# A change to a kernel

A Trainium2 kernel in Tile. Each change is traced through the code before it is run; then its result is given, and at the end why.

## The inputs

The reference program's inputs, by name, type and shape:

~~~text
x: float32 [3125, 256]
src: int32 [50000]
dst: int32 [50000]
edge_attr_64: float32 [50000, 64]
edge_type_16: int32 [50000]
edge_weight: float32 [50000]
edge_weight1: float32 [50000, 1]
node_type_100: int32 [3125]
node_vec1: float32 [3125, 1]
L0_gnn_weight: float32 [16, 256, 256]
L0_ffn_router_w: float32 [8, 256]
L0_ffn_w1: float32 [8, 256, 256]
L0_ffn_b1: float32 [8, 256]
L0_ffn_w2: float32 [8, 256, 256]
L0_ffn_b2: float32 [8, 256]
L1_gnn_embed_table: float32 [100, 256]
L1_gnn_W_dist: float32 [64, 256]
L1_gnn_b_dist: float32 [256]
L1_gnn_W_comb: float32 [512, 256]
L1_gnn_b_comb: float32 [256]
L1_ffn_attention_mask: float32 [8, 1, 1, 128]
L1_ffn_wr: float32 [256, 1]
L1_ffn_br: float32 [1]
L1_ffn_w1: float32 [256, 1024]
L1_ffn_b1: float32 [1024]
L1_ffn_w2: float32 [1024, 256]
L1_ffn_b2: float32 [256]
L2_gnn_W_self: float32 [256, 256]
L2_gnn_W_func: float32 [256, 256]
L2_gnn_W_att: float32 [1, 576]
L2_ffn_gate_w: float32 [256, 16]
L2_ffn_gate_b: float32 [16]
L2_ffn_w1: float32 [16, 256, 512]
L2_ffn_b1: float32 [16, 512]
L2_ffn_w2: float32 [16, 512, 256]
L2_ffn_b2: float32 [16, 256]
L2_ffn_gamma: float32 [256]
L2_ffn_beta: float32 [256]
L3_gnn_W_proj: float32 [256, 256]
L3_gnn_b_proj: float32 [256]
L3_gnn_W_l: float32 [256, 256]
L3_gnn_b_l: float32 [256]
L3_gnn_W_r: float32 [256, 256]
L3_gnn_gamma: float32 [256]
L3_gnn_beta: float32 [256]
L3_ffn_gamma: float32 [256]
L3_ffn_beta: float32 [256]
L3_ffn_Wr: float32 [256, 8]
L3_ffn_br: float32 [8]
L3_ffn_W1: float32 [8, 256, 512]
L3_ffn_b1: float32 [8, 512]
L3_ffn_W2: float32 [8, 512, 256]
L3_ffn_b2: float32 [8, 256]
~~~

## The kernel

This version passes the check below. Parts that the changes do not touch are left out, as marked.

~~~python
import math
from contextlib import ExitStack, contextmanager
import concourse.bass as bass
import concourse.tile as tile
from concourse import mybir
from concourse._compat import with_exitstack
from concourse.masks import make_identity
F32 = mybir.dt.float32
BF16 = mybir.dt.bfloat16
I32 = mybir.dt.int32
AF = mybir.ActivationFunctionType
OP = mybir.AluOpType
# ... lines 13 to 16 left out
P = 128
N = 3125
NT = 25
NP = NT * P
NV = N - (NT - 1) * P
D = 256
E = 50000
EP = 125
ET = 400
# ... lines 26 to 34 left out
GT = 5
# ... lines 36 to 38 left out
TN = 126
TV = N - (NT - 1) * TN
NX = NT * TN
GN = 6
GC = TN // GN
# ... lines 44 to 46 left out
EPAD = E + NPAD * P
F_SRC, F_CODE, F_NORM, F_DST, F_CUT, F_W0, F_W1, F_EID = range(8)
# ... lines 49 to 69 left out
def tile_gnn_ffn(ctx: ExitStack, tc: tile.TileContext, a: dict, out: bass.AP):
    nc = tc.nc
    per = ctx.enter_context(tc.tile_pool(name="per", bufs=1))
    small = ctx.enter_context(tc.tile_pool(name="small", bufs=2))
    dram = ctx.enter_context(tc.tile_pool(name="dram", bufs=1, space=DRAM))
# ... lines 75 to 77 left out
    def psums(**bufs):
        with tc.tile_pool(name="psum", bufs=1, space=PSUM) as p:
# ... lines 80 to 83 left out
    def ps(tag, shape):
        return banks["pool"].tile(shape, F32, name=tag, tag=tag, bufs=banks["bufs"][tag])
    flip = [0]
    def evac(dst, src):
        flip[0] ^= 1
        if flip[0]:
            nc.scalar.copy(dst, src)
        else:
            nc.vector.tensor_copy(dst, src)
# ... lines 93 to 98 left out
    def gather(dst, table, idx):
        return nc.gpsimd.indirect_dma_start(
            out=dst, out_offset=None, in_=table, in_offset=bass.IndirectOffsetOnAxis(ap=idx, axis=0))
# ... lines 102 to 104 left out
    def scatter(table, idx, src, group):
        st = put(table, idx, src)
        tc.declare_no_dep(st.ins, group=group, reason="each row has one place")
        tc.add_to_no_dep_group(group, st.ins)
    ident = per.tile([P, P], F32, name="ident")
    ones = per.tile([P, P], F32, name="ones")
    upper = per.tile([P, P], F32, name="upper")
    iota_f = per.tile([P, P], F32, name="iota_f")
    iota_p = per.tile([P, 1], F32, name="iota_p")
# ... lines 114 to 120 left out
    has = per.tile([P, NT], F32, name="has")
# ... lines 122 to 130 left out
    def flat(v):
        return v.rearrange("(p t) -> p t", p=EP)
    nc.gpsimd.memset(ones, 1.0)
    make_identity(nc, ident)
    nc.gpsimd.iota(iota_f, pattern=[[1, P]], base=0, channel_multiplier=0,
                   allow_small_or_imprecise_dtypes=True)
    nc.gpsimd.iota(iota_p, pattern=[[0, 1]], base=0, channel_multiplier=1,
                   allow_small_or_imprecise_dtypes=True)
    nc.gpsimd.affine_select(out=upper, in_=ones, compare_op=OP.is_gt, fill=0.0, base=0,
# ... lines 140 to 144 left out
    nc.vector.tensor_single_scalar(valid, iota_p, float(NV), op=OP.is_lt)
    def rsq_steps(s, key, v, n, pool, pre="rs_", bufs=2):
        m = v.shape[0]
        ve = pool.tile([P, n], F32, name=f"{pre}v{n}", bufs=bufs)[:m]
        r = pool.tile([P, n], F32, name=f"{pre}r{n}", bufs=bufs)[:m]
        q = pool.tile([P, n], F32, name=f"{pre}q{n}", bufs=bufs)[:m]
        s[key] = r
        nc.vector.tensor_scalar_add(ve, v, LN_EPS)
        yield
        nc.vector.tensor_scalar(q.bitcast(I32), ve.bitcast(I32), 1, None, op0=OP.arith_shift_right)
        yield
        nc.vector.tensor_scalar(r.bitcast(I32), q.bitcast(I32), -1.0, float(0x5F3759DF), op0=OP.mult, op1=OP.add)
        yield
        for _ in range(3):
            nc.vector.scalar_tensor_tensor(q, r, -0.5, r, op0=OP.mult, op1=OP.mult)
            yield
            nc.vector.tensor_tensor(q, q, ve, op=OP.mult)
            yield
            nc.vector.scalar_tensor_tensor(r, q, 1.5, r, op0=OP.add, op1=OP.mult)
            yield
    def rsqrt(v, n, pool=small, bufs=2):
        s = {}
        for _ in rsq_steps(s, "r", v, n, pool, bufs=bufs):
            pass
        return s["r"]
    def ln(dst, src, n, gamma=None, beta=None):
        m = src.shape[0]
        st = small.tile([P, n, 6], F32, name=f"ln_st{n}")[:m]
        mv = small.tile([P, n, 2], F32, name=f"ln_mv{n}")[:m]
        for t in range(n):
            nc.vector.bn_stats(st[:, t, :], src[:, t, :])
            nc.vector.bn_aggr(mv[:, t, :], st[:, t, :])
        r = rsqrt(mv[:, :, 1], n)
        for t in range(n):
            nc.vector.tensor_scalar(dst[:, t, :], src[:, t, :], mv[:, t, 0:1], r[:, t : t + 1],
# ... lines 180 to 185 left out
    def transpose(dst, src, n, copy=evac):
        for k in range(2):
            pt = ps("tp", [P, n, P])
            for i in range(n):
                nc.tensor.transpose(pt[:, i, :], src[:, i, k * P : (k + 1) * P], ident)
            copy(dst[:, k, :].rearrange("p (i j) -> p i j", j=P), pt)
# ... lines 192 to 196 left out
    def top2_steps(lg, nt, n, pool, comb, res, pre=""):
        h = lg.shape[0]
        io = iota_f[:h, :n].unsqueeze(1).to_broadcast([h, nt, n])
        m = [pool.tile([P, nt], F32, name=f"{pre}t2_m{i}_{nt}")[:h] for i in range(2)]
        oh = [pool.tile([P, nt, n], F32, name=f"{pre}t2_o{i}_{nt}")[:h] for i in range(2)]
        w = pool.tile([P, nt, n], F32, name=f"{pre}t2_w_{nt}")[:h]
        ix = pool.tile([P, nt], F32, name=f"{pre}t2_ix_{nt}")[:h]
        def full(x):
            return x.unsqueeze(2).to_broadcast([h, nt, n])
        for i in range(2):
# ... lines 207 to 214 left out
            nc.vector.tensor_tensor(oh[i], io, full(ix), op=OP.is_equal)
# ... lines 216 to 223 left out
        nc.scalar.activation(d, d, AF.Tanh, scale=0.5)
# ... lines 225 to 236 left out
    def top2(lg, nt, n, pool, comb):
        res = {}
        for _ in top2_steps(lg, nt, n, pool, comb, res):
            pass
        return res["oh"], res["w"]
    rec2 = dram.tile([E + P, 2], F32, name="rec2")
    dsr = dram.tile([EP + 1, ET], F32, name="dsr")
    md = dram.tile([5, EPAD], F32, name="md")
    md2 = dram.tile([3, EPAD], F32, name="md2")
    tab = dram.tile([NX, 2 * D], F32, name="tab")
    ex = dram.tile([NX, 2 * D], F32, name="ex")
    tabr = dram.tile([NX, VW], F32, name="tabr")
    tab2 = dram.tile([NP, ZW], F32, name="tab2")
    xg2, yg2, xg3, yg3 = ([dram.tile([places(n, c) + (k[0] == "x") * 2 * P * (c[1] - c[0]), D], F32, name=f"{k}_{i}") for i, c in enumerate(ch)]
                          for k, n, ch in (("xg2", 16, CH2), ("yg2", 16, CH2), ("xg3", 8, CH3), ("yg3", 8, CH3)))
    def split(pool, dsti, pre):
# ... lines 253 to 256 left out
        nc.vector.tensor_scalar(hii, dsti, 7, None, op0=OP.arith_shift_right)
        nc.vector.tensor_copy(hif, hii)
        nc.vector.tensor_copy(dstf, dsti)
        nc.vector.scalar_tensor_tensor(lof, hif, -128.0, dstf, op0=OP.mult, op1=OP.add)
        return hif, lof, dstf
    def onehots(eb, hif, lof, b):
# ... lines 263 to 265 left out
        nc.vector.tensor_tensor(oh, iota_f[:EP, :32].unsqueeze(1).to_broadcast([EP, BT, 32]),
                                hif[:, s].unsqueeze(2).to_broadcast([EP, BT, 32]), op=OP.is_equal)
        nc.vector.tensor_tensor(ol, iota_f[:EP, :].unsqueeze(1).to_broadcast([EP, BT, P]),
                                lof[:, s].unsqueeze(2).to_broadcast([EP, BT, P]), op=OP.is_equal)
        return oh, ol
    def before_nodes(pool, eb, hif, lof, pre):
# ... lines 272 to 283 left out
        pt = ps("tp", [P, 32])
        nc.tensor.transpose(pt, degr, ident[:32, :32])
        nc.vector.tensor_copy(deg, pt)
        pb = ps("tp", [P, 2, 32])
        nc.tensor.matmul(pb[:, 0, :], upper, deg, start=True, stop=True)
        nc.tensor.matmul(pb[:, 1, :], ones, deg, start=True, stop=True)
        nc.vector.tensor_copy(tot, pb[:, 1, :])
        nc.vector.tensor_tensor_scan(run, ones[:, :32], tot, 0.0, op0=OP.mult, op1=OP.add)
        nc.vector.tensor_sub(run, run, tot)
        nc.vector.tensor_tensor(beg, run, pb[:, 0, :], op=OP.add)
        return beg
    w1st = ctx.enter_context(ExitStack())
    wb = w1st.enter_context(tc.tile_pool(name="wb", bufs=1))
    wrel = wb.tile([P, 2, 16, D], F32, name="w_rel")
    wd = wb.tile([65, D], F32, name="w_d")
    mixI = wb.tile([P, NT], I32, name="mixI")
    startF = wb.tile([P, NT], F32, name="startF")
    unsorted = wb.tile([P, 1], F32, name="unsorted")
    prest = w1st.enter_context(ExitStack())
    pp = prest.enter_context(tc.tile_pool(name="pre", bufs=1))
    pb = prest.enter_context(tc.tile_pool(name="pre2", bufs=2))
    prest.enter_context(psums(tp=2, mm=2))
    dsti = pp.tile([EP, ET], I32, name="dsti")
    nc.sync.dma_start(dsti, flat(a["dst"]))
    d1 = pp.tile([EP, ET], I32, name="fl_d1")
    dn = a["dst"]
# ... lines 310 to 319 stand in the diff
        t = pp.tile([EP, ET], dt, name="e_" + name)
        nc.scalar.dma_start(t, flat(a[name]))
        return t
    srci = edge_in("src", I32)
    typi = edge_in("edge_type_16", I32)
    xs0 = []
    for i in range(5):
        xg = pp.tile([P, 5, D], F32, name=f"n_x{i}")
        t = 5 * i
        m = 5 if i < 4 else 4
        if i == 4:
            nc.gpsimd.memset(xg[:, 4, :], 0.0)
            nc.sync.dma_start(xg[:TV, 4, :], a["x"][(NT - 1) * TN :, :])
        nc.sync.dma_start(xg[:TN, :m], a["x"][t * TN : (t + m) * TN, :].rearrange("(t p) d -> p t d", p=TN))
        xs0.append(xg)
        if i == 0:
            wgt = edge_in("edge_weight", F32)
            norm = edge_in("edge_weight1", F32)
    nc.scalar.dma_start(wd[0:1, :], a["L1_gnn_b_dist"])
    nc.scalar.dma_start(wd[1:65, :], a["L1_gnn_W_dist"])
    eid = pp.tile([EP, ET], F32, name="e_eid")
    nc.gpsimd.iota(eid, pattern=[[1, ET]], base=0, channel_multiplier=ET, allow_small_or_imprecise_dtypes=True)
    none = pp.tile([1, ET], F32, name="e_none")
    nc.gpsimd.memset(none, -1.0)
# ... lines 344 to 367 stand in the diff
    col = pp.tile([P, 4], F32, name="q_col")
    stt = nc.vector.scalar_tensor_tensor
    nc.vector.tensor_scalar(col, iota_f[:, 1:5], float(GC), None, op0=OP.mult)
    nc.vector.tensor_scalar(col, col, iota_p, None, op0=OP.is_le, op1=OP.add, accum_out=fld)
    stt(grp, fld, -float(GC), iota_p, op0=OP.mult, op1=OP.add)
    nc.vector.tensor_scalar(off, fld, float(EPAD), None, op0=OP.mult)
    pf = ps("tp", [P, P])
    nc.tensor.transpose(pf, grp.to_broadcast([P, P]), ident)
    sel = wb.tile([P, R1], F32, name="q_sel")
    nc.vector.tensor_scalar(sel, pf[:, :R1], iota_p, None, op0=OP.is_equal)
    node = wb.tile([P, NT], F32, name="q_node")
# ... lines 379 to 384 stand in the diff
        with tc.tile_pool(name="srt", bufs=1) as ep, tc.tile_pool(name="srt2", bufs=2) as eb, \
                psums(acc=1, mm=2, tp=1):
            room = wrel.rearrange("p k r d -> p (k r d)")[:EP]
            cols = room[:, : 8 * ET].rearrange("p (t q) -> p t q", q=8)
            lower = ep.tile([P, P], F32, name="lower")
            nc.gpsimd.affine_select(out=lower, in_=ones, compare_op=OP.is_gt, fill=0.0, base=0,
                                    pattern=[[-1, P]], channel_multiplier=1)
            for v, q in ((srci, Q_SRC), (typi, Q_TYP), (wgt, Q_W), (norm, Q_W1), (dsti, Q_DST)):
                nc.vector.tensor_copy(cols[:, :, q], v)
            for q in (Q_EW, RW - 1):
                nc.vector.memset(cols[:, :, q], 0.0)
            nc.vector.tensor_copy(cols[:, :, Q_EID], eid)
            a3 = bcast(a["L2_gnn_W_att"][:, 2 * D :], 64, ep, "s_a3")
            hif, lof, dstf = split(ep, dsti, "s_")
            beg = before_nodes(ep, eb, hif, lof, "s_")
            pt = ps("tp", [32, P])
            nc.tensor.transpose(pt, beg, ident)
# ... lines 402 to 404 left out
            cnt = eb.tile([32, P], F32, name="s_cnt")
            nc.tensor.matmul(pc, ident[:32, :32], begr, start=True, stop=False, skip_group_check=True)
            nc.scalar.copy(cnt, pc)
            dstt = a["dst_t"]
            attr = a["edge_attr_64"].rearrange("(p t) d -> p t d", p=EP)
            for b in range(ET // BT):
                s = slice(b * BT, (b + 1) * BT)
                n = BT * EP
                row = eb.tile([P, n], I32, name="s_row")
                nc.sync.dma_start(row, bass.AP(tensor=dstt.tensor, offset=dstt.offset + b * n, ap=[[0, P], [1, n]]))
                rhi = eb.tile([32, n], I32, name="s_rhi", bufs=1)
                nc.vector.tensor_scalar(rhi, row[:32], 7, None, op0=OP.arith_shift_right)
                oht = eb.tile([32, n], F32, name="s_oht", bufs=1)
                nc.vector.tensor_scalar(oht, rhi, iota_p[:32], None, op0=OP.is_equal)
                oh, ol = onehots(eb, hif, lof, b)
                before = eb.tile([EP, 2, BT], F32, name="s_before")
                junk = eb.tile([EP, P], F32, name="s_junk")
                for i in range(BT):
                    j = b * BT + i
                    e = slice(i * EP, (i + 1) * EP)
                    pg = ps("mm", [EP, P])
                    nc.tensor.matmul(pg, oht[:, e], cnt, start=True, stop=True)
                    nc.vector.scalar_tensor_tensor(junk, iota_f[:EP, :], lof[:, j : j + 1], pg, op0=OP.is_equal,
                                                   op1=OP.mult, accum_out=before[:, 0, i : i + 1])
                    nc.vector.scalar_tensor_tensor(junk[:, :EP], row[:EP, e], dstf[:, j : j + 1], lower[:EP, :EP],
                                                   op0=OP.is_equal, op1=OP.mult, accum_out=before[:, 1, i : i + 1])
                    if j < ET - 1:
                        nc.tensor.matmul(pc, oh[:, i, :], ol[:, i, :], start=False, stop=False,
                                         skip_group_check=True)
                        cnt = eb.tile([32, P], F32, name="s_cnt")
                        nc.scalar.copy(cnt, pc)
# ... lines 436 to 441 left out
                nc.vector.tensor_tensor(prod, at, a3[:EP].unsqueeze(1).to_broadcast([EP, BT, 64]), op=OP.mult)
# ... lines 443 to 453 left out
            for v, q in ((srci, Q_SRC), (typi, Q_TYP), (wgt, Q_W), (norm, Q_W1), (dsti, Q_DST), (ews, Q_EW),
                         (eid, Q_EID)):
# ... lines 456 to 458 left out
    dstf = pp.tile([EP, ET], F32, name="e_dstf")
    nc.vector.tensor_copy(dstf, dsti)
    nc.sync.dma_start(dsr[1:, :], dstf)
    nc.sync.dma_start(dsr[:1, :], none)
    nc.sync.dma_start(flat(md[F_DST, :E]), dstf)
    pf = ps("tp", [P, EP])
    nc.tensor.transpose(pf, dstf[:, 0:1].to_broadcast([EP, P]), ident[:EP, :EP])
    first = wb.tile([P, EP], F32, name="first")
    nc.vector.tensor_copy(first, pf)
    class Search:
        def __init__(self, pool, bufs, m, node, begin, pre):
            self.pool, self.bufs, self.m, self.node, self.begin, self.pre = pool, bufs, m, node, begin, pre
            self.row = pool.tile([P, NT], F32, name=pre + "row")
            self.rowi = pool.tile([P, NT], I32, name=pre + "rowi")
            self.rows = {}
        def heads(self, t):
            junk = self.bufs.tile([P, EP], F32, name="q_heads")
            nc.vector.tensor_scalar(junk, first, self.node[:, t : t + 1], None, op0=OP.is_lt, op1=OP.add,
                                    accum_out=self.row[:, t : t + 1])
        def places(self, s):
            row = self.row[:, s]
            nc.vector.tensor_scalar(row, row, 1.0, None, op0=OP.max)
            nc.vector.tensor_copy(self.rowi[:, s], row)
            nc.vector.tensor_scalar(row, row, float(ET), -float(ET), op0=OP.mult, op1=OP.add)
        def fetch(self, t):
            self.rows[t] = self.bufs.tile([P, ET], F32, name="q_rows", bufs=2)
            gather(self.rows[t][: self.m], dsr, self.rowi[: self.m, t : t + 1])
        def count(self, t):
            r = self.rows.pop(t)
            m = self.m
            nc.vector.tensor_scalar(r[:m], r[:m], self.node[:m, t : t + 1], None, op0=OP.is_lt, op1=OP.add,
                                    accum_out=self.begin[:m, t : t + 1])
            nc.vector.tensor_add(self.begin[:m, t : t + 1], self.begin[:m, t : t + 1], self.row[:m, t : t + 1])
    find = Search(wb, wb, GC, node, startF, "q_")
# ... lines 493 to 506 stand in the diff
    nc.vector.tensor_single_scalar(lt, wgt, CUTOFF, op=OP.is_lt)
    nc.vector.tensor_scalar(ci, wgt, 1.0 / (2 * CUTOFF), None, op0=OP.mult)
# ... lines 509 to 537 stand in the diff
            for g in list(gens):
                try:
                    next(g)
                except StopIteration:
                    gens.remove(g)
    def starts(t, n, pf):
        nc.tensor.matmul(pf[:R1, :n], sel[:GC, :], startF[:GC, t : t + n], start=True, stop=True)
        nc.vector.tensor_scalar(mixI[:R1, t : t + n], pf[:R1, :n], off[:R1], None, op0=OP.add)
    def meta_load(t, pool):
        m = pool.tile([R1, P], F32, name="m_m", bufs=2)
        gather(m, words(md), mixI[:R1, t : t + 1])
# ... lines 549 to 577 stand in the diff
            w[name] = dst
            nc.scalar.dma_start(dst, src)
        def rows(m, name):
            k, n = m.shape
# ... lines 582 to 587 stand in the diff
        yield
        w["01"] = pool.tile([P, 8, 2, 256], F32, name="w_01")
        w["02"] = pool.tile([P, 8, 2, 256], F32, name="w_02")
        for e in range(8):
            nc.scalar.dma_start(w["01"][:, e], a["L0_ffn_w1"][e].rearrange("(k p) f -> p k f", p=P))
            yield
            nc.scalar.dma_start(w["02"][:, e], a["L0_ffn_w2"][e].rearrange("(f p) d -> p f d", p=P))
            yield
        loads("c", *rows(a["L1_gnn_W_comb"], "c"))
        yield
        nc.scalar.dma_start(wfa[:, :, :D], a["L2_gnn_W_func"].rearrange("(k p) n -> p k n", p=P))
        loads("bc", pool.tile([P, D], F32, name="w_bc"), same(a["L1_gnn_b_comb"], D))
        loads("wr", pool.tile([P, D], F32, name="w_wr"), same(a["L1_ffn_wr"], D))
        yield
    def first_zeros():
        exv = ex.rearrange("(p r) d -> p (r d)", p=TN)
        for c in range(0, NT * 2 * D, ET):
            nc.sync.dma_start(exv[:, c : c + ET], zero[:TN])
            yield
        nc.sync.dma_start(tab2[NX:, :], zero[: NP - NX, :ZW])
        nc.sync.dma_start(rec2[E:, :], zero[:, :2])
        for f in range(3):
            nc.sync.dma_start(md2[f, E:].rearrange("(p c) -> p c", c=P), zero[:NPAD, :P])
# ... lines 611 to 618 left out
    def beyond(eb, pt):
        with tc.If(nc.values_load(ovf_i[:1, :1], min_val=0, max_val=1) > 0):
            of = eb.tile([8, 1], F32, name="o_of", bufs=1)
            oi = eb.tile([8, 1], I32, name="o_oi", bufs=1)
            nc.vector.tensor_scalar(of, iota_p[:8], float(EPAD), None, op0=OP.mult)
            with tc.For_i(0, -(-E // P), 1):
# ... lines 625 to 634 left out
                gather(m[:5], words(md), oi[:5])
                gather(m2[:3], words(md2), oi[:3])
                nc.tensor.transpose(pt[:, 0, :5], m[:5], ident[:5, :5])
                nc.tensor.transpose(pt[:, 0, 5:8], m2[:3], ident[:3, :3])
                nc.vector.tensor_copy(mt, pt[:, 0, :8])
                nc.vector.tensor_scalar(dst, mt[:, F_DST : F_DST + 1], float(NX - 1), None, op0=OP.min)
                stt(typ, mt[:, F_DST : F_DST + 1], -16.0, mt[:, F_CODE : F_CODE + 1], op0=OP.mult, op1=OP.add)
                nc.vector.tensor_copy(ix[:, 0:1], mt[:, F_SRC : F_SRC + 1])
                nc.vector.tensor_copy(ix[:, 1:2], mt[:, F_EID : F_EID + 1])
                nc.vector.tensor_copy(ix[:, 2:3], dst)
                nc.vector.memset(at1, 1.0)
                gather(xe, tab, ix[:, 0:1])
                gather(at1[:, 1:], a["edge_attr_64"], ix[:, 1:2])
                for k in range(2):
                    nc.tensor.transpose(pt[:, 0, :P], xe[:, k * P : (k + 1) * P], ident)
                    nc.vector.tensor_copy(xt[:, k, :], pt[:, 0, :P])
                nc.vector.memset(msg, 0.0)
                for r in range(16):
                    for k in range(2):
                        nc.tensor.matmul(pt[:, 1, :], xt[:, k, :], wrel[:, k, r, :], start=(k == 0), stop=(k == 1))
                    nc.vector.tensor_scalar(cf, typ, float(r), mt[:, F_W0 : F_W0 + 1], op0=OP.is_equal, op1=OP.mult)
                    stt(msg[:, :D], pt[:, 1, :], cf, msg[:, :D], op0=OP.mult, op1=OP.add)
                f, same = xt[:65, 1, :], xt[:, 0, :]
                nc.tensor.transpose(pt[:65, 0, :P], at1, ident)
                nc.vector.tensor_copy(f, pt[:65, 0, :P])
                nc.tensor.matmul(pt[:, 1, :], f, wd, start=True, stop=True)
                stt(msg[:, D:], pt[:, 1, :], mt[:, F_W1 : F_W1 + 1], xe[:, D:], op0=OP.mult, op1=OP.mult)
                nc.tensor.transpose(pt[:, 0, :P], dst.to_broadcast([P, P]), ident)
                nc.vector.tensor_scalar(same, pt[:, 0, :P], dst, None, op0=OP.is_equal)
                nc.tensor.matmul(pt.rearrange("p i d -> p (i d)"), same, msg, start=True, stop=True)
                gather(xe, ex, ix[:, 2:3])
                nc.vector.tensor_add(xe, xe, pt.rearrange("p i d -> p (i d)"))
                put(ex, ix[:, 2:3], xe)
    def stage_one(late, cp, eb):
# ... lines 669 to 671 left out
        mts, sis, raw = {}, {}, {0: first_meta}
# ... lines 673 to 677 left out
        def meta(t):
            pt = bank()[:, 0, :R1]
            nc.tensor.transpose(pt, raw.pop(t), ident[:R1, :R1])
# ... lines 681 to 685 left out
            c, d, u = mt[:, F_CODE], mt[:, F_DST], mt[:, F_CUT]
            nc.vector.tensor_scalar_add(d, d, -float(TN * t))
            stt(c, c, -16.0 * TN * t, j96, op0=OP.add, op1=OP.subtract)
# ... lines 689 to 704 left out
        nxt = {"g": 0, "f": 0, "s": 0}
        def fetch_rows():
            k = nxt["g"]
            if k < len(wins):
                nxt["g"] += 1
                t, j = wins[k]
                rows[k] = eb.tile([P, 2 * D], F32, name="g", bufs=G_BUFS)
                gather(rows[k], tab, sis[t][:, j : j + 1])
        def fetch_feats():
            k = nxt["f"]
            if k < len(wins):
                nxt["f"] += 1
                t, j = wins[k]
                feats[k] = eb.tile([65, P], F32, name="f", bufs=F_BUFS)
                v = nc.values_load(mixI[j : j + 1, t : t + 1], engines={EN.SP}, min_val=0, max_val=E)
                nc.sync.dma_start(feats[k], a["attr_t"][:, bass.ds(v, P)])
        def build():
            k = nxt["s"]
            if k < len(wins):
                nxt["s"] += 1
# ... lines 725 to 730 left out
                nc.vector.tensor_scalar(s0, iota_f[:, :GW], m[:, F_CODE, j : j + 1], m[:, F_NORM, j : j + 1],
                                        op0=OP.is_equal, op1=OP.mult)
                nc.vector.tensor_scalar(s1, iota_f[:, a : a + m1], m[:, F_DST, j : j + 1], m[:, F_CUT, j : j + 1],
                                        op0=OP.is_equal, op1=OP.mult)
                sums[k] = s0, s1
        cur = {}
        def window(k):
            t, j = wins[k]
            if not second[k]:
                cur["c"] = ps("c0", [P, 2, D])
            pc, g = cur["c"], rows[k]
# ... lines 742 to 756 left out
        def add_up(t, b):
            if b == 0:
                cur["agg"] = ps("agg", [P, D])
            agg, begun = cur["agg"], b > 0
# ... lines 761 to 773 left out
        def weigh(t, i):
            if i == 0:
                cur["f"] = ps("f0", [P, D])
            for r in (2 * i, 2 * i + 1):
                for h in range(2):
                    nc.tensor.matmul(cur["f"][:TN], aT[:, h, r, :], wrel[:, h, r, :], start=(r == 0 and h == 0),
                                     stop=(r == 15 and h == 1))
            if i == 7:
                x = x_of[t // 2][:TN, t % 2, :]
                nc.vector.tensor_add(x, x, cur["f"][:TN])
# ... lines 784 to 794 left out
        def load_e(q, i):
            n = size(q)
            e = e_of[q, i] = eb.tile([P, 2, D], F32, name=f"e{i}", bufs=1)
            nc.sync.dma_start(e[:TN, :n], rows126(ex, 2 * q, n)[:, :, i * D : (i + 1) * D])
        def flip_rows(n, src, dst, k):
            pt = bank().rearrange("p i d -> p (i d)")[:, : n * TN]
            for i in range(n):
                nc.tensor.transpose(pt[:, i * TN : (i + 1) * TN], src[:TN, i, k * P : (k + 1) * P], ident[:TN, :TN])
            nc.scalar.copy(dst[:, k, : n * TN], pt)
        def norm_steps(n, src, pre, put_):
            s = {}
            st = eb.tile([P, 2, 6], F32, name=pre + "st", bufs=1)[:TN]
            mv = eb.tile([P, 2, 2], F32, name=pre + "mv", bufs=1)[:TN]
            for i in range(n):
                nc.vector.bn_stats(st[:, i, :], src[:, i, :])
            for i in range(n):
                nc.vector.bn_aggr(mv[:, i, :], st[:, i, :])
            yield
            for k, _ in enumerate(rsq_steps(s, "r", mv[:, :n, 1], n, eb, pre, 1)):
                if k % 3 == 2:
                    yield
            nm = eb.tile([P, 2], F32, name=pre + "nm", bufs=1)[:TN, :n]
            stt(nm, mv[:, :n, 0], -1.0, s["r"], op0=OP.mult, op1=OP.mult)
            yield
            for i in range(n):
                put_(i, s["r"][:, i : i + 1], nm[:, i : i + 1])
            yield
        xt_of, comb_of = {}, {}
        def route(q):
# ... lines 824 to 828 left out
            yield from norm_steps(n, x, "a_", lambda i, r, b: nc.scalar.activation(
                xn[:, i, :], x[:, i, :], AF.Identity, bias=b, scale=r))
# ... lines 831 to 845 left out
            for k, _ in enumerate(top2_steps(lg[:TN, :n], n, 8, cp, comb[:TN, :n], {})):
# ... lines 847 to 850 left out
            for i in range(n):
                nc.tensor.transpose(pt[:8, i, :], comb[:TN, i, :], ident[:TN, :TN])
# ... lines 853 to 861 left out
        def experts(q):
# ... lines 863 to 865 left out
            for e in range(9):
# ... lines 867 to 869 left out
                if e < 8:
                    h = eb.tile([P, 2, 2 * TN], F32, name="b_h0", bufs=2)
                    for i in range(2):
# ... lines 873 to 876 left out
                        nc.scalar.activation(h[:, i, : n * TN], ph, AF.Gelu,
                                             bias=w["b01"][:, 2 * e + i : 2 * e + i + 1])
                        yield
                if last is not None:
                    for i in range(n):
# ... lines 882 to 885 left out
                        stt(x[:TN, i, :], py, comb_of[q][:TN, i, e - 1 : e], x[:TN, i, :], op0=OP.mult, op1=OP.add)
                        yield
                last = h
        def combine(q):
# ... lines 890 to 895 left out
            steps = norm_steps(n, x, "c_", lambda i, r, b: nc.scalar.activation(
                xn[:, i, :], x[:, i, :], AF.Identity, bias=b, scale=r))
# ... lines 898 to 916 left out
            nc.vector.tensor_tensor(x, x, w["bc"][:TN].unsqueeze(1).to_broadcast([TN, n, D]), op=OP.add)
            yield
            v = eb.tile([P, 2 * VW], F32, name="v", bufs=1)[:TN].rearrange("p (i d) -> p i d", i=2)
            yield from norm_steps(n, x, "c_", lambda i, r, b: nc.scalar.activation(
                v[:, i, V_M:], x[:, i, :], AF.Identity, bias=b, scale=r))
# ... lines 922 to 924 left out
            steps = norm_steps(n, y, "c_", lambda i, r, b: nc.scalar.activation(
                v[:, i, V_N : V_N + D], v[:, i, V_X : V_X + D], AF.Identity, bias=b, scale=r))
            for i in range(n):
                junk = eb.tile([P, D], F32, name="junk", bufs=1)
                t = 2 * q + i
                m = TV if t == NT - 1 else TN
                stt(junk[:m], v[:m, i, V_M:], 1.0, w["wr"][:m], op0=OP.mult, op1=OP.mult,
                    accum_out=wt[:m, t : t + 1])
# ... lines 933 to 948 left out
            nc.sync.dma_start(rows126(tab2, 2 * q, n), z[:TN, :n])
            nc.sync.dma_start(rows126(tabr, 2 * q, n), v[:, :n])
            yield
        class Flow:
            PARTS = ((route, 22, 25), (experts, 32, 56), (combine, 34, 52))
            def __init__(self, q):
                self.q, self.part, self.gen = q, 0, None
# ... lines 956 to 988 left out
        for _ in range(2):
            build()
        for _ in range(F_BUFS):
            fetch_feats()
        for _ in range(G_BUFS):
# ... lines 994 to 1027 left out
        for _ in bg:
            pass
    def background(eb, bank):
        def flatb():
            return bank().rearrange("p i d -> p (i d)")
        def tp(width):
# ... lines 1034 to 1085 left out
        for i in range(2):
# ... lines 1087 to 1091 left out
            for k in range(2):
                junk = eb.tile([P, D], F32, name="w_junk", bufs=1)
# ... lines 1094 to 1157 left out
        nc.tensor.matmul(pk, ones, cum, start=True, stop=True)
# ... lines 1159 to 1161 left out
        nc.vector.tensor_tensor_scan(base, ones, tot, 0.0, op0=OP.mult, op1=OP.add)
# ... lines 1163 to 1166 left out
        nxt = chosen(0)
        for t in range(NT):
            sel, nxt = nxt, (chosen(t + 1) if t + 1 < NT else None)
# ... lines 1170 to 1198 left out
        nxt = both(0)
        yield
        for t0 in range(0, NT, 5):
# ... lines 1202 to 1210 left out
        nc.vector.tensor_single_scalar(has, degR, 0.0, op=OP.is_gt)
# ... lines 1212 to 1247 left out
    with tc.tile_pool(name="late", bufs=1) as late, tc.tile_pool(name="cp", bufs=1) as cp, \
            tc.tile_pool(name="eb", bufs=2) as eb, psums(c0=2, pw=2, agg=1, f0=1, w=2):
# ... lines 1250 to 1271 left out
    with tc.tile_pool(name="f1", bufs=1) as fp, tc.tile_pool(name="f1b", bufs=2) as fb, psums(mm=3, y=3, tp=2):
# ... lines 1273 to 1281 left out
            pt = ps("tp", [P, n])
# ... lines 1283 to 1285 left out
        junk = fp.tile([P, NT], F32, name="f_junk")
# ... lines 1287 to 1290 left out
        nc.vector.tensor_scalar(junk, wtb, 0.0, None, op0=OP.is_ge, op1=OP.add, accum_out=c1)
# ... lines 1292 to 1298 left out
        for sh in range(28, -1, -4):
# ... lines 1300 to 1305 left out
            cnt = fp.tile([P, 16], F32, name="f_cnt")
# ... lines 1307 to 1310 left out
            nc.vector.tensor_scalar(pick16[:, :n], total(cnt[:, :n], n, "f_t"), kk, None, op0=OP.is_ge, op1=OP.add,
                                    accum_out=c1)
# ... lines 1313 to 1327 left out
        with tc.If(tie > 0):
            with tc.tile_pool(name="f1t", bufs=1) as tp_:
                row = tp_.tile([P, NX], F32, name="f_row")
# ... lines 1331 to 1338 left out
                    pt = ps("tp", [P, P])
                    nc.tensor.transpose(pt, wtb[:, t : t + 1].to_broadcast([P, P]), ident)
                    nc.vector.tensor_copy(row[:, t * TN : (t + 1) * TN], pt[:, :TN])
                for t in range(NT):
                    w_ = wtb[:, t : t + 1]
                    nc.vector.tensor_scalar(less, row[:, :N], w_, None, op0=OP.is_gt, op1=OP.add,
                                            accum_out=cn[:, t, 0:1])
# ... lines 1346 to 1352 left out
        pm = ps("tp", [P, 2, NT])
# ... lines 1354 to 1375 left out
        nc.vector.tensor_tensor(oh, oh, pick.unsqueeze(2).to_broadcast([P, NT, KB]), op=OP.mult)
# ... lines 1377 to 1394 left out
                ph = ps("mm", [P, n * P])
# ... lines 1396 to 1428 left out
        for j in range(len(jobs) + 2):
            nxt = blocks_of(*jobs[j]) if j < len(jobs) else None
# ... lines 1431 to 1440 left out
    def turned(dst, src, scale=None, bias=None):
        m = src.shape[0]
        pt = ps("tp", [P, 512])[:, : 2 * P].rearrange("p (k c) -> p k c", k=2)
# ... lines 1444 to 1447 left out
        else:
            for k in range(2):
                nc.scalar.activation(dst[:, k, :], pt[:, k, :m], AF.Identity, bias=bias[:, k : k + 1],
                                     scale=scale[:, k : k + 1])
# ... lines 1452 to 1472 left out
    class Plan:
# ... lines 1474 to 1490 left out
        def run(self, until=None, rings=()):
            while self.chains:
# ... lines 1493 to 1507 left out
                start, _, engine, c = min((b for b in best if b[0] <= first + 0.05), key=lambda b: (b[3][0], b[3][1], b[0], b[1]))
# ... lines 1509 to 1526 left out
    def turned_steps(TP, dst, src, f, us, scale=None, bias=None, which=("ACT",)):
# ... lines 1528 to 1530 left out
        pt = ps("tp", [P, 512])[:, : 2 * P].rearrange("p (k c) -> p k c", k=2)
# ... lines 1532 to 1534 left out
        for k in range(1 if scale is None else 2):
# ... lines 1536 to 1538 left out
            elif plan[0].on == "ACT":
                nc.scalar.activation(dst[:, k, :], pt[:, k, :m], AF.Identity, bias=bias[:, k : k + 1],
                                     scale=scale[:, k : k + 1])
# ... lines 1542 to 1547 left out
    def norm_steps(dst, src, n, pool, pre, ready, twice=False, which=("ACT",)):
        st = pool.tile([P, GT, 6], F32, name=pre + "st", bufs=1)
        mv = pool.tile([P, GT, 2], F32, name=pre + "mv", bufs=1)
        nm = pool.tile([P, GT], F32, name=pre + "nm", bufs=1)
# ... lines 1552 to 1582 left out
                xf = yield from turned_steps(R["tp"], xt, src[:, i, :], ready[i], us, *args, **kw)
# ... lines 1584 to 1597 left out
    class Experts:
        def __init__(self, key, n, act, chunks, pool, xg, yg, scale=None, bias=None):
# ... lines 1600 to 1631 left out
        def route(self, c, t0, g, lg, f, residual, R, pre="ro_"):
# ... lines 1633 to 1666 left out
            mx, q, pf = small_("mx", [1]), small_("q", [2, GT])[:, :, :g], small_("pf", [2, GT])[:, :, :g]
# ... lines 1668 to 1709 left out
                pt = ps("tp", [P, 512])[:n, :P]
# ... lines 1711 to 1758 left out
        def run(self, c, R):
            pool, (_, _, m, k) = self.pool, self.chunks[c]
            cols = m * k
            def turn(e):
# ... lines 1763 to 1767 left out
                for q in range(2):
                    f = yield "PE", 0.13 * k, (xl, R["tp"])
                    free = R["tp"].take()
                    pt = ps("tp", [P, 512])
# ... lines 1772 to 1776 left out
                    if self.scale is not None:
                        nc.scalar.activation(xt[:, q, :], pt[:, :cols], AF.Identity, bias=self.bias[:, q : q + 1],
                                             scale=self.scale[:, q : q + 1])
# ... lines 1780 to 1793 left out
                    ph = ps("mm", [P, 512])[:, :cols]
# ... lines 1795 to 1820 left out
        def rest(self, tiles):
            n, pool = self.n, self.pool
            pt = ps("tp", [P, 512])
# ... lines 1824 to 1829 left out
            with tc.If(nc.values_load(ovi[:1, :1], min_val=0, max_val=1) > 0):
                ec = pool.tile([P, 1], F32, name="ro_ec")
                nc.vector.memset(ec, 0.0)
                with tc.For_i(0, n, 1):
                    row = pool.tile([P, 1], I32, name="ro_row")
# ... lines 1835 to 1848 left out
                            ph = ps("mm", [P, 512])[:, :P]
# ... lines 1850 to 1876 left out
    with tc.tile_pool(name="g2", bufs=2) as gp, \
            tc.tile_pool(name="w2", bufs=1) as wp, psums(tp=2, mm=2, y=1, u=2, pu=1):
# ... lines 1879 to 1950 left out
        def attend():
            for t in order2:
# ... lines 1953 to 1955 left out
                f = yield from turned_steps(R["tp"], xt, xn, xin[t], 0.36)
# ... lines 1957 to 1965 left out
                nm = gp.tile([P, 1], F32, name="g_nm")
# ... lines 1967 to 2011 left out
        def table3(tiles, pre, before, after):
            yield None, 0.0, (before,)
            t0, g = tiles[0], len(tiles)
# ... lines 2015 to 2028 left out
                f = yield from turned_steps(R["tp"], xt, XN[:, t, :], ready[i], 0.36, which=("ACT", "DVE"))
# ... lines 2030 to 2064 left out
    with tc.tile_pool(name="w3", bufs=1) as wp:
# ... lines 2066 to 2072 left out
        with tc.tile_pool(name="g3", bufs=2) as gp, psums(tp=3, mm=4):
# ... lines 2074 to 2088 left out
            def stats(t):
                h = NV if t == NT - 1 else P
                for i in range(2):
                    nc.vector.bn_stats(bs[:, i, t, :], Y[:, i, t * P : t * P + h])
# ... lines 2093 to 2108 left out
                        py = ps("mm", [P, P])
# ... lines 2110 to 2116 left out
        mv = wp.tile([P, 2, 2], F32, name="c_mv")
# ... lines 2118 to 2121 left out
        nm = wp.tile([P, 2], F32, name="c_nm")
        stt(nm, mv[:, :, 0], -1.0, ga, op0=OP.mult, op1=OP.mult)
        nc.vector.tensor_add(be, be, nm)
        with tc.tile_pool(name="f3", bufs=1) as fp, psums(tp=2, mm=2, y=2, u=2):
# ... lines 2126 to 2133 left out
            def route3(c, t0, g, pre, before, after):
# ... lines 2135 to 2137 left out
                for t in range(t0, t0 + g):
                    yn = fp.tile([P, 2, P], F32, name=pre + "yn", bufs=2)
                    f = yield "ACT", 0.85, ()
                    for k in range(2):
                        nc.scalar.activation(yn[:, k, :], Y[:, k, t * P : (t + 1) * P], AF.Identity,
                                             bias=be[:, k : k + 1], scale=ga[:, k : k + 1])
# ... lines 2144 to 2230 left out
~~~

## The check

Each version is built for the chip and then run in the instruction-level simulator with its race detector on. The run must end, and the outputs must be finite and agree with the reference within bounds. A version can fail by a data race, a semaphore race, a deadlock, NaN or inf, wrong values, a read of memory that it has not written, or a refusal by the build. The simulator fills memory that was never written with NaN and refuses most reads of bytes that still belong to an earlier tile. Tile gives a tile its slot at its first write; tiles of one tag take their slots in the order in which the code first writes them, while other ready work may be reordered; a deadlock over slots is found when the kernel is built. The race detector takes semaphore waits and drains, with what follows from them, as order. Queue order serves between TensorE's matmuls and transposes, except in the row-tile case below; on another engine it does not order a compute instruction's write after an earlier compute instruction's read, whatever the distance. It also counts as data races, when nothing orders them, two engines on one PSUM bank and 32-partition quadrant, reads included; two matmuls from different row tiles of one tiling mode into one bank and quadrant; and two Pool instructions in which different Q7 cores both read or both write the same 16 partitions, the cores being counted from each operand's start partition. A wait on an engine's compute instruction covers its earlier compute instructions. Most reads of SBUF or PSUM bytes last written under another tensor's name are refused, padding included.

## Change 1, to the kernel above

~~~diff
--- before.py
+++ after.py
@@ -310,10 +310,16 @@
     nc.vector.memset(d1, N)
     nc.sync.dma_start(d1[: EP - 1, :], dn[1 : 1 + (EP - 1) * ET].rearrange("(p t) -> p t", t=ET))
     nc.sync.dma_start(d1[EP - 1 :, : ET - 1], dn[1 + (EP - 1) * ET :].rearrange("(p t) -> p t", p=1))
+    junk = pp.tile([EP, ET], F32, name="fl_junk")
+    cnt = pp.tile([EP, 1], F32, name="fl_cnt")
+    nc.vector.scalar_tensor_tensor(junk, dsti, 0.0, d1, op0=OP.add, op1=OP.is_gt, accum_out=cnt)
+    pf = ps("tp", [P, 1])
+    nc.tensor.matmul(pf, ones[:EP, :], cnt, start=True, stop=True)
+    nc.vector.tensor_scalar(unsorted, pf, 1.0, None, op0=OP.min)
+    uns_i = wb.tile([1, 1], I32, name="uns_i")
+    nc.vector.tensor_copy(uns_i, unsorted[:1, :])
     zi = pp.tile([TN, NT], I32, name="l_z")
-    emb = pp.tile([100, D], F32, name="l_emb")
     nc.scalar.dma_start(zi, a["node_type_100"])
-    nc.scalar.dma_start(emb, a["L1_gnn_embed_table"])
     def rows126(table, t, n):
         return table[t * TN : (t + n) * TN, :].rearrange("(t p) d -> p t d", p=TN)
     def edge_in(name, dt):
@@ -344,24 +350,6 @@
     pads = pp.tile([NPAD, 5, P], F32, name="e_pads")
     for f in range(5):
         nc.gpsimd.memset(pads[:, f, :], float({F_DST: DPAD, F_CODE: 16 * DPAD}.get(f, 0)))
-    zf = pp.tile([TN, NT], F32, name="l_zf")
-    nc.vector.tensor_copy(zf, zi)
-    ohz = pp.tile([100, NX], F32, name="l_oh")
-    for t in range(0, NT, 4):
-        n = min(4, NT - t)
-        pt = ps("tp", [P, 4, TN])
-        for i in range(n):
-            nc.tensor.transpose(pt[:100, i, :], zf[:, t + i : t + i + 1].to_broadcast([TN, 100]), ident[:TN, :TN])
-        nc.vector.tensor_scalar(ohz[:, t * TN : (t + n) * TN], pt[:100, :n].rearrange("p i j -> p (i j)"),
-                                iota_p[:100], None, op0=OP.is_equal)
-    junk = pp.tile([EP, ET], F32, name="fl_junk")
-    cnt = pp.tile([EP, 1], F32, name="fl_cnt")
-    nc.vector.scalar_tensor_tensor(junk, dsti, 0.0, d1, op0=OP.add, op1=OP.is_gt, accum_out=cnt)
-    pf = ps("tp", [P, 1])
-    nc.tensor.matmul(pf, ones[:EP, :], cnt, start=True, stop=True)
-    nc.vector.tensor_scalar(unsorted, pf, 1.0, None, op0=OP.min)
-    uns_i = wb.tile([1, 1], I32, name="uns_i")
-    nc.vector.tensor_copy(uns_i, unsorted[:1, :])
     off = wb.tile([P, 1], F32, name="q_off")
     grp = pp.tile([P, 1], F32, name="q_grp")
     fld = pp.tile([P, 1], F32, name="q_fld")
@@ -379,6 +367,11 @@
     six = wb.tile([P, 1], F32, name="q_six")
     nc.vector.tensor_scalar(six, iota_p, float(GN), None, op0=OP.mult)
     nc.vector.tensor_scalar(node, iota_f[:, :NT], float(TN), six, op0=OP.mult, op1=OP.add)
+    trow = [pp.tile([P, 5, 2 * D], F32, name=f"n_row{i}") for i in range(5)]
+    def species(t):
+        gather(trow[t // 5][:TN, t % 5, D:], a["L1_gnn_embed_table"], zi[:, t : t + 1])
+    for t in range(5):
+        species(t)
     uns = nc.values_load(uns_i[:1, :1], min_val=0, max_val=1)
     with tc.If(uns > 0):
         rec = dram.tile([E, RW], F32, name="rec")
@@ -493,14 +486,20 @@
     for t in range(2):
         find.heads(t)
     find.places(slice(0, 2))
+    for t in range(5, 8):
+        species(t)
     for t in range(2):
         find.fetch(t)
+    for t in range(8, 15):
+        species(t)
     nc.vector.tensor_copy(srcf, srci)
     code = pp.tile([EP, ET], F32, name="e_code")
     stt(code, dstf, 16.0, typi, op0=OP.mult, op1=OP.add)
     nc.sync.dma_start(flat(md[F_SRC, :E]), srcf)
     nc.sync.dma_start(flat(md[F_CODE, :E]), code)
     nc.sync.dma_start(flat(md[F_NORM, :E]), norm)
+    nc.sync.dma_start(flat(md2[F_EID - 5, :E]), eid)
+    nc.sync.dma_start(md[:, E:].rearrange("f (p c) -> p f c", c=P), pads)
     lt = pp.tile([EP, ET], F32, name="e_lt")
     cu = pp.tile([EP, ET], F32, name="e_cu")
     ci = pp.tile([EP, ET], I32, name="e_ci")
@@ -509,29 +508,27 @@
     stt(cu, ci, -2 * CUTOFF, wgt, op0=OP.mult, op1=OP.add)
     nc.scalar.activation(cu, cu, AF.Abs)
     nc.scalar.activation(cu, cu, AF.Sin, bias=half_pi[:EP], scale=-math.pi / CUTOFF)
-    def stats(i, s):
-        xg = xs0[i]
-        for k in range(5):
-            nc.vector.bn_stats(s["st"][:, k, :], xg[:TN, k, :])
-            yield
-            if k:
-                nc.vector.bn_aggr(s["mv"][:, k - 1, :], s["st"][:, k - 1, :])
-                yield
-        nc.vector.bn_aggr(s["mv"][:, 4, :], s["st"][:, 4, :])
-    def start_norm(i):
-        return {k: pb.tile([P, 5] + ([w] if w else []), F32, name="n_" + k, bufs=2)[:TN]
-                for k, w in (("st", 6), ("mv", 2), ("nm", 0))}
-    def finish(i, s):
-        stt(s["nm"], s["mv"][:, :, 0], -1.0, s["r"], op0=OP.mult, op1=OP.mult)
-        row = pb.tile([P, 5, 2 * D], F32, name="n_row", bufs=3)
-        for k in range(5):
-            t = 5 * i + k
-            pe = ps("mm", [P, D])
-            nc.tensor.matmul(pe[:TN], ohz[:, t * TN : (t + 1) * TN], emb, start=True, stop=True)
-            nc.scalar.activation(row[:TN, k, :D], xs0[i][:TN, k, :], AF.Identity, bias=s["nm"][:TN, k : k + 1],
-                                 scale=s["r"][:TN, k : k + 1])
-            evac(row[:TN, k, D:], pe[:TN])
-        nc.sync.dma_start(rows126(tab, 5 * i, 5), row[:TN])
+    mv = pp.tile([P, NT, 2], F32, name="n_mv")[:TN]
+    def stats(t0, t1):
+        for t in range(t0, t1):
+            st = pb.tile([P, 6], F32, name="n_st", bufs=4)[:TN]
+            nc.vector.bn_stats(st, xs0[t // 5][:TN, t % 5, :])
+            yield
+            nc.vector.bn_aggr(mv[:, t, :], st)
+            yield
+    def norms(t0, t1, rs, shared):
+        nm = pb.tile([P, NT], F32, name="n_nm")[:TN, : t1 - t0]
+        stt(nm, mv[:, t0:t1, 0], -1.0, rs["r"], op0=OP.mult, op1=OP.mult)
+        for t in range(t0, t1):
+            i, k = t // 5, t % 5
+            r, b = rs["r"][:, t - t0 : t - t0 + 1], nm[:, t - t0 : t - t0 + 1]
+            x, y = xs0[i][:TN, k, :], trow[i][:TN, k, :D]
+            if shared and k % 2:
+                nc.vector.tensor_scalar(y, x, r, b, op0=OP.mult, op1=OP.add)
+            else:
+                nc.scalar.activation(y, x, AF.Identity, bias=b, scale=r)
+            if k == 4:
+                nc.sync.dma_start(rows126(tab, 5 * i, 5), trow[i][:TN])
     def weave(a, b):
         gens = [a, b]
         while gens:
@@ -549,29 +546,28 @@
         return m
     srt = wb.tile([P, 1], F32, name="srt")
     nc.vector.tensor_scalar(srt, unsorted, -1.0, 1.0, op0=OP.mult, op1=OP.add)
-    cur = start_norm(0)
-    for _ in stats(0, cur):
+    part = 10
+    for _ in stats(0, part):
         pass
-    nc.sync.dma_start(md[:, E:].rearrange("f (p c) -> p f c", c=P), pads)
-    for i in range(5):
-        nxt = start_norm(i + 1) if i < 4 else None
-        weave(rsq_steps(cur, "r", cur["mv"][:, :, 1], 5, pb), stats(i + 1, nxt) if nxt else iter(()))
-        if i == 0:
-            nc.vector.tensor_scalar(cu, cu, 1.0, 0.5, op0=OP.add, op1=OP.mult)
-            nc.vector.tensor_mul(cu, cu, lt)
-            nc.vector.tensor_scalar(lt, cu, srt[:EP], None, op0=OP.mult)
-            nc.sync.dma_start(flat(md[F_CUT, :E]), lt)
-        finish(i, cur)
-        if i == 0:
-            for t in range(2):
-                find.count(t)
-            starts(0, 2, ps("tp", [P, 2]))
-            first_meta = meta_load(0, wb)
-        cur = nxt
+    rs = {}, {}
+    weave(rsq_steps(rs[0], "r", mv[:, :part, 1], part, pb), stats(part, part + 5))
+    nc.vector.tensor_scalar(cu, cu, 1.0, 0.5, op0=OP.add, op1=OP.mult)
+    nc.vector.tensor_mul(cu, cu, lt)
+    nc.vector.tensor_scalar(lt, cu, srt[:EP], None, op0=OP.mult)
+    nc.sync.dma_start(flat(md[F_CUT, :E]), lt)
     nc.sync.dma_start(flat(md2[F_W1 - 5, :E]), cu)
-    nc.sync.dma_start(flat(md2[F_EID - 5, :E]), eid)
-    nc.scalar.dma_start(wrel[:, 0], a["L0_gnn_weight"][:, :P, :].rearrange("r p o -> p r o"))
-    nc.scalar.dma_start(wrel[:, 1], a["L0_gnn_weight"][:, P:, :].rearrange("r p o -> p r o"))
+    norms(0, part, rs[0], False)
+    for t in range(2):
+        find.count(t)
+    starts(0, 2, ps("tp", [P, 2]))
+    first_meta = meta_load(0, wb)
+    for t in range(15, NT):
+        species(t)
+    for _ in stats(part + 5, NT):
+        pass
+    for _ in rsq_steps(rs[1], "r", mv[:, part:, 1], NT - part, pb):
+        pass
+    norms(part, NT, rs[1], True)
     prest.close()
     def late_weights(pool, w):
         def loads(name, dst, src):
@@ -582,6 +578,9 @@
             return pool.tile([P, k // P, n], F32, name="w_" + name), m.rearrange("(k p) n -> p k n", p=P)
         def same(src, n):
             return bass.AP(tensor=src.tensor, offset=src.offset, ap=[[0, P], [1, n]])
+        for k in range(2):
+            nc.scalar.dma_start(wrel[:, k], a["L0_gnn_weight"][:, k * P : (k + 1) * P, :].rearrange("r p o -> p r o"))
+            yield
         loads("rw0", *rows(a["L0_ffn_router_w"], "rw0"))
         loads("b01", pool.tile([P, 16], F32, name="w_b01"), a["L0_ffn_b1"])
         loads("b02", pool.tile([8, D], F32, name="w_b02"), a["L0_ffn_b2"])
~~~

### Trace

1. Hunks in order.
   - H1: the unsorted test (`fl_junk`, `fl_cnt`, `pf` in tag `tp`, `unsorted`, `uns_i`) moves up. The `emb` tile and its load go.
   - H2: `zf`, `ohz`, their transposes and the old place of the test go.
   - H3: five `trow` tiles [P,5,512] in `pp` and `species(t)` are added, with gathers 0..4 ahead of the `If`.
   - H4: gathers 5..14 are added. The `eid` and `pads` stores move up.
   - H5: `stats` and `norms` are rewritten over `mv` [126,25,2], `n_st` (bufs 4) and `n_nm`. Tag `mm` loses its matmuls.
   - H6: the order of the normalisation changes, with `part = 10`. Gathers 15..24 are added. The `wrel` loads go from here.
   - H7: `wrel` is loaded in `late_weights`, with two new yields.

2. Unsorted test. Is anything read before it exists? `dsti` and `d1` are filled above it. `d1` is memset to N, rows 0..123 are replaced by one DMA, and row 124 gets columns 0..398 from the next, so column 399 keeps N. `ones` is memset early. `cnt` has EP=125 rows against `ones[:EP]`. `pf` takes one `tp` slot and is read by the next vector instruction. `nc.values_load(uns_i...)` still comes after the write of `uns_i`. The later `pf = ps("tp", [P, P])` rebinds the name after its last use. Closed.

3. Removed names. `emb`, `ohz` and `zf` have their printed uses only in removed lines. `zi` keeps its load, `nc.scalar.dma_start(zi, a["node_type_100"])`, over all [126,25]. Tag `mm` remains declared in `psums(tp=2, mm=2)`. An unused tag demands no bank beyond its earlier two, so the inner `psums(acc=1, mm=2, tp=1)` gets at least what it had: 4 + 4 = 8 banks.

4. Gather operands. For t=0 the destination is `trow[0][:126, 0, 256:512]`, the index `zi[:, 0:1]` is [126,1], and each table row has 256 floats. The old load filled `emb` [100,256] from the same table, so widths agree. For t=13 it is `trow[2]`, k=3; for t=24 it is `trow[4]`, k=4. The old one-hot column j of tile t was `zf[j,t]`, so row p of the product was table row `zi[p,t]`: the gather gives the same row. It is a Pool DMA; the Trainium skill's DMA page puts indirect transfers on GPSIMD.

5. Can an index leave the table? Tile 24 has TV = 3125 - 3024 = 101 real rows and 25 padded ones. A pad value outside 0..99 would have given a zero row before and would be out of bounds now. The host-side fill of `node_type_100` is left out, so this rests open. A fill of 0 would be harmless; no printed line shows another value.

6. Gather coverage. The calls are `range(5)`, `range(5, 8)`, `range(8, 15)` and `range(15, NT)`: 5+3+7+10 = 25 tiles, each once. `norms(0, 10)` stores `trow[0]` at t=4 and `trow[1]` at t=9, whose gathers 0..9 are already issued. `norms(10, 25)` stores 2, 3 and 4 at t=14, 19 and 24, after gathers 10..24. Each store reads [:126,:5,:512]. Columns 256..511 come from five gathers and columns 0..255 from five ACT or DVE writes. All are accesses through one tile's name, so the store waits for them. Gathers of one tile write disjoint k, so their lack of mutual completion order does no harm.

7. Is `trow` reused? The five names are distinct (`n_row0`..`n_row4`) with bufs=1 and one allocation each. No rotation exists, so no slot cycle. `prest.close()` comes after the last store is traced, and later users of the bytes wait for the releases.

8. Statistics. For t=0, `st` is [126,6], bn_stats reads `xs0[0][:126,0,:]`, and bn_aggr writes `mv[:,0,:]`. For t=4 `st` returns to the first of 4 slots, whose reader was traced long before. For t=24 the input is `xs0[4][:126,4,:]`: the memset covers all P rows and the DMA replaces 0..100. Variance 0 on pad rows gives rsqrt of `LN_EPS`, finite. Coverage is 0..9, then 10..14 in the weave, then 15..24.

9. Weave. `rsq_steps` reads `mv[:, :10, 1]`, while `stats(10, 15)` writes columns 10..14, which are disjoint. `weave` runs until both generators stop, so the last Newton step is traced. `s[key] = r` is set at the first next, so `rs[0]["r"]` exists for `norms`. The second call has n=15 under names `rs_v15`, `rs_r15` and `rs_q15`; the first has 10. No tag is shared, and `r` of each remains live.

10. Norm operands. `nm` is [126,10], then [126,15], matching `mv[:, t0:t1, 0]` and `rs["r"]`. For t=10, r and b are column 0; for t=24 they are column 14. Scale r and bias -mean*r give (x-mean)*r. On DVE, `tensor_scalar(y, x, r, b, mult, add)` computes the same with two fp32 pointer scalars; the Trainium skill's VectorE page asks that two such scalars share a dtype. Everything starts at partition 0. Tile orders the same-engine read of `nm` after `stt` by its access history.

11. Moved stores. `pads` is memset on Pool well above, and its DMA covers `md[:, E:]`, disjoint from `flat(md[f, :E])`. `eid` comes from iota and is rewritten in the sort branch, which stands before the store. `F_EID - 5` = 2 and `F_W1 - 5` = 1 lie inside `md2` [3, EPAD]. `F_CUT` is stored before `meta_load(0, wb)`, and so are the other four fields and the pads. `lt` is scaled by `srt`, computed ahead.

12. Search. `q_rows` has bufs=2: fetches 0 and 1 fill both slots, counts 0 and 1 pop both before `starts(0, 2, ...)`. `startF` columns 0..1 are then written before the matmul on `sel[:GC]`. The species gathers between them touch no `q_rows` slot.

13. `wrel` load. Old: two DMAs before `prest.close()`. New: k=0 and k=1 with the same shape, P rows by 16 by 256, traced in `late_weights`. Does a reader stand before it? The printed readers are `weigh` and `beyond`, both in the later pool scope; the sort branch's `room` is written and read in its own scope, earlier. The consumer of `late_weights` is in left-out lines 1250 to 1271 or in `stage_one`. A consumer that drains it ahead of the windows is sound. One that advances a fixed number of steps would shift `rw0` by two steps. The printed lines do not settle this. The new loads come first in the generator, so they precede every other late weight.

14. Space. Added: `trow` 5*10240 = 51200 bytes. Removed: `n_row` 3*10240 = 30720, `ohz` 12600, `emb` 1024, `zf` about 128. Net growth is about 6.7 KiB, with a few hundred bytes for `mv`, `n_st`, `n_nm` and the wider `rs_` tiles. The peak is probably inside the sort branch: `wrel` 32768, `xs0` 25600, `trow` 51200, some fifteen 1600-byte tiles, and then `srt` tiles that depend on the unprinted `BT`. The tiles of `per` are partly left out too. The total cannot be formed, so this remains a risk.

15. Weighing. No printed line gives a fault. Open points, in order of when they would be met, are the space in the sort branch, the stepping of `late_weights`, and the pad values of `node_type_100`. The riskiest new access is the whole-tile store `rows126(tab, 5 * i, 5), trow[i][:TN]`, closed by the species ranges, which put each store's own five gathers before it. The forecast is a pass.

Verdict before the run: it passes the check (chance of passing: 81 in 100).

### Result

The version passed the check. It also gave the right result on a Trainium2 chip.

## Why change 1 passed

A near version produced NaN or inf:

~~~text
NonfiniteError: md_100 has 2688 nan elements, 20% of the runs that the gather moves
~~~

From that version to this one:

~~~diff
--- before.py
+++ after.py
@@ -491,4 +491,6 @@
     for t in range(2):
         find.fetch(t)
+    for t in range(8, 15):
+        species(t)
     nc.vector.tensor_copy(srcf, srci)
     code = pp.tile([EP, ET], F32, name="e_code")
@@ -550,4 +552,9 @@
     rs = {}, {}
     weave(rsq_steps(rs[0], "r", mv[:, :part, 1], part, pb), stats(part, part + 5))
+    nc.vector.tensor_scalar(cu, cu, 1.0, 0.5, op0=OP.add, op1=OP.mult)
+    nc.vector.tensor_mul(cu, cu, lt)
+    nc.vector.tensor_scalar(lt, cu, srt[:EP], None, op0=OP.mult)
+    nc.sync.dma_start(flat(md[F_CUT, :E]), lt)
+    nc.sync.dma_start(flat(md2[F_W1 - 5, :E]), cu)
     norms(0, part, rs[0], False)
     for t in range(2):
@@ -555,11 +562,6 @@
     starts(0, 2, ps("tp", [P, 2]))
     first_meta = meta_load(0, wb)
-    for t in range(8, NT):
+    for t in range(15, NT):
         species(t)
-    nc.vector.tensor_scalar(cu, cu, 1.0, 0.5, op0=OP.add, op1=OP.mult)
-    nc.vector.tensor_mul(cu, cu, lt)
-    nc.vector.tensor_scalar(lt, cu, srt[:EP], None, op0=OP.mult)
-    nc.sync.dma_start(flat(md[F_CUT, :E]), lt)
-    nc.sync.dma_start(flat(md2[F_W1 - 5, :E]), cu)
     for _ in stats(part + 5, NT):
         pass
~~~

The place that could most easily have broken is the first metadata gather. `first_meta = meta_load(0, wb)` reads `words(md)` through `mixI`, and its runs span the fields `F_SRC`, `F_CODE`, `F_NORM`, `F_DST` and `F_CUT`. Every field must be stored, in trace order, ahead of that read. Four come earlier. The fifth is `nc.sync.dma_start(flat(md[F_CUT, :E]), lt)`, which stands after the weave and before `norms(0, part, rs[0], False)`, so before the gather.

In the near version that store, with the three vector lines that make `lt`, stood after `meta_load(0, wb)`. Tile makes a reader wait only for writes traced before it, so the gather read a field that the simulator had filled with NaN. The message fits: one field of five is 20%, and 2688 elements are 21 runs of `P` = 128, one for each of `GC` = 126 // 6 = 21 groups. The message names only `md_100`. That the field is `F_CUT` follows from the differing lines, which move no other store into `md`. The `md2` store that moved along is not read by this gather.

The deciding rule, that memory never written is filled with NaN, which the gather from the DRAM table `md` then meets, comes from the check's text and the message. That the write must be traced first follows from Tile's dependency tracking.

The trace in hindsight. The forecast was right. Step 11 decided it: "`F_CUT` is stored before `meta_load(0, wb)`, and so are the other four fields and the pads". Step 15 instead ranked the `trow` store as the riskiest access, which steps 6 and 8 had covered with 25 tiles each once.

Step 14 is false in "Net growth is about 6.7 KiB": 51200 - 30720 - 12600 - 1024 - 128 = 6728 bytes, about 6.57 KiB. The "some fifteen 1600-byte tiles" there fits the whole pool `pre`. The printed lines make nine of them before the sort branch and five after it, and the allocation of `srcf` is not printed.

The pass settles that the build found space and that the checked data gave no bad embedding row. It also settles that the two added yields in `late_weights` did no harm in the run. Steps 5, 13 and 14 had rested on left-out lines for these.

To carry over. When stores to a multi-field DRAM table are moved around a gather that reads all its fields, list each field's store and check that every one is traced before the first gather.
